# A change to a kernel

A Trainium2 kernel in raw Bass. Each change is traced through the code before it is run; then its result is given, and at the end why.

## The inputs

From the reference program:

~~~python
kernel_name = 'mk_conv_seq_d1_conv_nchw256_4bc06a'
_drawn_inputs = setup_inputs
def setup_inputs(seed: int = 0):
    np.random.seed(seed)
    _w = jnp.asarray
    def _rec_inputs():
        import jax
        import jax.numpy as jnp
        _gk = jax.random.key(seed)
        x = 7.22e-05 + 1 * jax.random.normal(jax.random.fold_in(_gk, 1), (32, 256, 32, 32), jnp.float32)
        return x
    x = _rec_inputs()
    def _L0_conv_setup():
        import jax, jax.numpy as jnp
        import numpy as np
        T_FRAME = 8
        BN_EPS = 1e-05
        def _conv1x1(x_flat, w, b):
            return jnp.einsum('oc,ncp->nop', w, x_flat) + b[None, :, None]
        key = jax.random.key(seed)
        ks = jax.random.split(key, 9)
        N, C, H, W = (32, 256, 32, 32)
        scale = 1.0 / np.sqrt(C)
        return {'x': jax.random.normal(ks[0], (N, C, H, W), dtype=jnp.float32), 'w1': jax.random.normal(ks[1], (C, C), dtype=jnp.float32) * scale, 'b1': jax.random.normal(ks[2], (C,), dtype=jnp.float32) * 0.01, 'w2': jax.random.normal(ks[3], (C, C), dtype=jnp.float32) * scale, 'b2': jax.random.normal(ks[4], (C,), dtype=jnp.float32) * 0.01, 'w0': jax.random.normal(ks[5], (C, C), dtype=jnp.float32) * scale, 'b0': jax.random.normal(ks[6], (C,), dtype=jnp.float32) * 0.01, 'gamma': jax.random.normal(ks[7], (C,), dtype=jnp.float32) * 0.1 + 1.0, 'beta': jax.random.normal(ks[8], (C,), dtype=jnp.float32) * 0.01}
    _L0_conv_all = _L0_conv_setup()
    _L0_conv_in = {k: v for k, v in _L0_conv_all.items() if k in ('w1', 'b1', 'w2', 'b2', 'w0', 'b0', 'gamma', 'beta', )}
    del _L0_conv_all
    return {
        "x": x,
        "L0_conv_w1": _L0_conv_in["w1"],
        "L0_conv_b1": _L0_conv_in["b1"],
        "L0_conv_w2": _L0_conv_in["w2"],
        "L0_conv_b2": _L0_conv_in["b2"],
        "L0_conv_w0": _L0_conv_in["w0"],
        "L0_conv_b0": _L0_conv_in["b0"],
        "L0_conv_gamma": _L0_conv_in["gamma"],
        "L0_conv_beta": _L0_conv_in["beta"],
    }
def setup_inputs(seed=0):
    import zlib
    import numpy as np
    out = dict(_drawn_inputs(seed))
    spreads = {}
    factors = {'L0_conv_b1': 8.0, 'L0_conv_b2': 8.0, 'L0_conv_b0': 8.0, 'L0_conv_beta': 8.0}
    for name, (base, spread) in spreads.items():
        noise = np.random.default_rng([zlib.crc32(name.encode()), seed]).standard_normal(out[name].shape)
        drawn = base * np.exp(spread * noise) if base else spread * noise
        out[name] = jnp.asarray(drawn.astype(out[name].dtype))
    for name, factor in factors.items():
        out[name] = (out[name] * factor).astype(out[name].dtype)
    return out
~~~

## The kernel

This version passes the check below. Parts that the changes do not touch are left out, as marked.

~~~python
from contextlib import ExitStack
import numpy as np
import concourse.bass as bass
from concourse import mybir
from concourse.alu_op_type import AluOpType as ALU
ACT = mybir.ActivationFunctionType
F32 = mybir.dt.float32
F32R = mybir.dt.float32r
AX_X = mybir.AxisListType.X
P = 128
T = 8
SBUF_START = 16640
EPS = 1e-5
STEPS = T - 1
STRIPS = 8
SLOTS = STEPS * STRIPS
BLOCK = 32
CARRY = 4
LAG = 8
HEAD = 12
XRING = 3
LAST = 2
STAGES = 2
N_STRIP = SLOTS
N_PAIR = SLOTS // 4
N_Z = 2 * STEPS
N_VAL = 4 * T
N_SPLIT = 2 * T
N_OUT = 4 * T
CARRIED = 16 * 16
def nth(v, per_video, index):
    return v * per_video + (index + 1)
def values_of_slot(k, last=False):
    step, strip = divmod(k, STRIPS)
    if k == SLOTS - 1:
        return [] if last else [4 * T + j for j in range(4)]
    if step < 2:
        return [4 * (step + 1) + j for j in range(4)] if strip == STRIPS - 1 else []
    return [4 * (step + 1) + 2 * (strip - 4) + j for j in range(2)] if strip in (4, 5) else []
def nth_by_two(v, per_video, index):
    assert per_video % 2 == 0 and index % 2 == 1
    return (v * (per_video // 2) + (index + 1) // 2) * 2
def units_of_slot(k):
    units = [("scores", k)]
    step, strip = divmod(k, STRIPS)
    if strip == STRIPS - 1:
        units += [("z", 2 * (step + 1) + m) for m in range(2)]
    units += [("values", index) for index in values_of_slot(k)]
    return units
BUFFERS = 3
UNITS = [u for k in range(SLOTS) for u in units_of_slot(k)]
assert len(UNITS) % BUFFERS == 0
BUFFER = {u: n % BUFFERS for n, u in enumerate(UNITS)}
def before_in_buffer(unit):
    n = UNITS.index(unit) - BUFFERS
    kind, index = UNITS[n]
    return (kind, index) if n >= 0 else (kind, index - {"scores": N_STRIP, "z": N_Z, "values": N_VAL}[kind])
def out_quarter(k):
    step, eighth = divmod(k - LAG, STRIPS)
    return step, eighth // 4, eighth % 4 // 2, eighth % 2 == 1
def out_tiles(k):
    step, half, m, _ = out_quarter(k)
    if step == 0:
        return [(f, 4 * half + 2 * m + f) for f in range(2)]
    if step > 0:
        return [(step + 1, 4 * (step + 1) + 2 * half + m)]
    frame = step + 1 + STEPS
    return [(frame, 4 * frame + 2 * half + m - N_OUT)]
def conv_attention_norm(nc, x, w1, b1, w2, b2, w0, b0, gamma, beta, out):
    N, C, H, W = x.shape
    HW = H * W
    VIDEOS = N // T
    assert C == 2 * P and HW == STRIPS * P and N % T == 0
    SCALE = float(C) ** -0.5
    CW = C + 2
    HALF = HW // 2
    x_d = x.rearrange("n (c p) h w -> n p c (h w)", p=P)
    out_d = out.rearrange("n (c p) h w -> n p c (h w)", p=P)
    attended_d = nc.dram_tensor("attended", (N, P, 2, HW), F32, kind="Internal").ap()
    with ExitStack() as ctx:
        def sem(name):
            return ctx.enter_context(nc.semaphore(name))
        places = {}
        top = [SBUF_START]
        def sb(name, shape, dt, at=None):
            size = int(np.prod(shape[1:])) * 4
            places[name] = top[0] if at is None else at
            if at is None:
                top[0] += -(-size // 32) * 32
            return nc.alloc_sbuf_tensor_at(name, shape, dt, offset=places[name])
        def psum(name, shape):
            return ctx.enter_context(nc.psum_tensor(name, shape, F32))
        stats = sb("stats", [P, 2, 2 * N, 6], F32)
# ... lines 94 to 106 left out
        scores_done = sem("scores_done")
# ... lines 108 to 112 left out
        flipped = sem("flipped")
        carried = [sem(f"carried{i}") for i in range(2)]
# ... lines 115 to 119 left out
        z_done = sem("z_done")
        z_hi = sem("z_hi")
        z_split = sem("z_split")
        values_done = sem("values_done")
# ... lines 124 to 126 left out
        out_copied = sem("out_copied")
        stats_done = sem("stats_done")
        out_stored = [sem(f"out_stored{i}") for i in range(STAGES)]
# ... lines 130 to 133 left out
        Q = sb("Q", [P, 2, P // BLOCK, 2, STRIPS, BLOCK], F32)
        turned = sb("turned", [P, 2 * P // BLOCK, STRIPS, BLOCK], F32)
        probs = sb("probs", [P, HW], F32)
        stage = sb("stage", [P, STAGES, HALF], F32)
# ... lines 138 to 152 left out
        xh, xl = xs[:, :, 0], xs[:, :, 1]
        zh, zl = zs[:, 0], zs[:, 1]
        vh, vl = vs[:, :, 0], vs[:, :, 1]
        ph, pl = ps[:, :, 0], ps[:, :, 1]
        sp = [psum(f"sp{i}", [P, 2, HALF]) for i in range(BUFFERS)]
        op = [psum(f"op{i}", [P, HALF]) for i in range(2)]
        FRAME = 2 * HW * 4
        homes = [("xs", 0), ("xs", 2), ("vs", 0), ("xs", 4), ("zs", 0), ("Q", 0), ("ps", 0), ("ps", 2)]
        RING = len(homes)
        ROUNDS = N // RING
        assert N % RING == 0
        pairs = [sb(f"pair{i}", [P, 2, 2, HW], F32, at=places[name] + k * FRAME) for i, (name, k) in enumerate(homes)]
        moments = sb("moments", [P, 2, 2], F32)
        varied = sb("varied", [P, 2], F32)
        root = sb("root", [P, 2], F32)
        guess = sb("guess", [P, 2], F32)
        error = sb("error", [P, 2], F32)
        gain = sb("gain", [P, 2], F32)
        offset = sb("offset", [P, 2], F32)
        chain = sem("chain")
        var_ready = sem("var_ready")
        root_ready = sem("root_ready")
        affine_ready = sem("affine_ready")
        pair_loaded = [sem(f"pair_loaded{i}") for i in range(RING)]
        pair_scaled = sem("pair_scaled")
        pair_summed = sem("pair_summed")
        pair_stored = [sem(f"pair_stored{i}") for i in range(RING)]
        w1_s, w2_s, w0_s = [sb(name, [P, 2, C], F32, at=places["Q"] + n * 2 * C * 4)
                            for n, name in enumerate(("w1_s", "w2_s", "w0_s"))]
        def strip_blocks(parts, k):
            first = k % 2 + 8 * (k // 2 % 2)
            return parts[:, first:first - k % 2 + 8:2]
        def strip_of(parts, k):
            blocks = parts.shape[1]
            first = k % 2 + (8 * (k // 2 % 2) if blocks == HALF // BLOCK else 0)
            return parts[:, first:first - k % 2 + 8:2].rearrange("p i j s -> p i (j s)")
        def last_strip(k):
            unit = ("z", 2 * STEPS + k % 2)
            return sp[BUFFER[unit]][:].rearrange("p a (j q) -> p (a j) q", q=P)
        def arrival(k):
            return turned[:] if k // 2 % 2 == 0 else strips_landing[:, (k // 4) % 2]
        landing = sb("landing", [P, XRING, 2, 2, HW], F32, at=places["xs"])[:, :, 1]
        strips_landing = sb("strips_landing", list(ps.shape), F32, at=places["ps"])[:, :, 1]
        def span(a, b):
            return slice(a * P, b * P)
        with nc.Block() as block:
            @block.gpsimd
            def _(pool):
                nc.gpsimd.memset(ident[:], 0.0).then_inc(ident_zero, 1)
                pool.wait_ge(ident_zero, 1)
                nc.gpsimd.affine_select(out=ident[:], in_=ident[:], compare_op=ALU.not_equal, fill=1.0,
                                        base=0, pattern=[[-1, P]], channel_multiplier=1).then_inc(ident_ready, 1)
                def turned_lo_of(v, k):
                    half = (k // 4) % 2
                    pool.wait_ge(turned_hi, nth(v, N_STRIP, k))
                    nc.gpsimd.tensor_tensor(strip_of(pl[:, half], k), strip_of(arrival(k), k),
                                            strip_of(ph[:, half].bitcast(F32), k), ALU.subtract
                                            ).then_inc(turned_split, 1)
                for k in range(CARRY, HEAD):
                    turned_lo_of(0, k - CARRY)
                with pool.Fori(0, VIDEOS - 1) as v:
                    for k in range(HEAD, SLOTS):
                        turned_lo_of(v, k - CARRY)
                    for k in range(HEAD):
                        turned_lo_of(v + 1, k - CARRY)
                for k in range(HEAD, SLOTS + CARRY - LAST):
                    turned_lo_of(VIDEOS - 1, k - CARRY)
            @block.sync
            def _(sp_):
                for dst, src in ((w1_s, w1), (w2_s, w2)):
                    sp_.dma_start(dst[:], src.rearrange("(t p) c -> p t c", p=P)).then_inc(products_loaded, 16)
                sp_.dma_start(w0_s[:], w0.rearrange("(t p) c -> p t c", p=P)).then_inc(weights_loaded, 16)
                with nc.allow_non_contiguous_dma(reason="columns of 256 numbers"):
                    for dst, src in ((b1_c, b1), (b2_c, b2)):
                        sp_.dma_start(dst[:], src.rearrange("(t p) -> p t", p=P)).then_inc(weights_loaded, 16)
                    sp_.dma_start(landing[:, 0], x_d[0]).then_inc(x_loaded, 16)
                    for dst, src in ((b0_c, b0), (gamma_c, gamma), (beta_c, beta)):
                        sp_.dma_start(dst[:], src.rearrange("(t p) -> p t", p=P)).then_inc(columns_loaded, 16)
                def load_x(v, frame):
                    sp_.dma_start(landing[:, frame % T % XRING], x_d[v * T + frame]).then_inc(x_loaded, 16)
                def carry(v, k):
                    sp_.wait_ge(flipped, nth(v, N_STRIP, k))
                    if k // 2 % 2 == 0 and not (isinstance(v, int) and nth(v, N_STRIP, k - 4) <= 0):
                        sp_.wait_ge(turned_split, nth_by_two(v, N_STRIP, k - 4))
                    to = arrival(k)
                    base = to.shape[1] - 2 * P // BLOCK if k // 2 % 2 else 0
                    for i in range(P // BLOCK):
                        for j in range(P // BLOCK):
                            sp_.dma_start(
                                to[BLOCK * j:BLOCK * (j + 1), base + 2 * i:base + 2 * i + 2],
                                Q[BLOCK * i:BLOCK * (i + 1), k // 2 % 2, j]).then_inc(carried[k // 2 % 2], 16)
                def load_pair(n, i):
                    sp_.dma_start(pairs[i][:, 0], attended_d[n]).then_inc(pair_loaded[i], 16)
                    sp_.dma_start(pairs[i][:, 1], x_d[n]).then_inc(pair_loaded[i], 16)
                def slot(v, k, first=False, last=False, tail=False):
                    step, strip = divmod(k, STRIPS)
                    if not tail:
                        if k % 4 == 1:
                            carry(v, k)
                    _, half, m, second = out_quarter(k)
                    if second and not (first and k < LAG):
                        for frame, tile in out_tiles(k):
                            n = v * T + (frame if tile >= 0 else frame - T)
                            sp_.wait_ge(out_copied, nth(v, N_OUT, tile))
                            sp_.dma_start(attended_d[n][:, m, half * HALF:(half + 1) * HALF],
                                          stage[:, tile % STAGES, :]).then_inc(out_stored[tile % STAGES], 16)
                    if k == SLOTS - 5 and not last and not tail:
                        sp_.wait_ge(x_hi, nth(v, N_SPLIT, 2 * 7))
                        load_x(v, T)
                    if strip == STRIPS - 1 and not (last and step == STEPS - 1) and not tail:
                        sp_.wait_ge(z_done, nth(v, N_Z, 2 * (step + 1) + 1))
                        load_x(v, step + 2 if step < STEPS - 1 else T + 1)
                    if k % 4 == 3 and not tail and not (last and k >= SLOTS - LAST):
                        carry(v, k)
                sp_.wait_ge(x_hi, 1)
                load_x(0, 1)
                for k in range(HEAD):
                    slot(0, k, first=True)
                with sp_.Fori(0, VIDEOS - 1) as v:
                    for k in range(HEAD, SLOTS):
                        slot(v, k)
                    for k in range(HEAD):
                        slot(v + 1, k)
                end = VIDEOS - 1
                left = {
                    STRIPS * 6: [(0, [(z_done, nth(end, N_Z, 2 * 6 + 1))])],
                    SLOTS - 2: [(1, [(values_done, nth(end, N_VAL, 4 * 7 + 3))])],
                    SLOTS: [(2, [(out_done, nth(end, N_OUT, 4 * 6 + 3))]),
                            (3, [(scores_done, VIDEOS * N_STRIP)]), (4, [])],
                    SLOTS + 1: [(5, [(carried[0], VIDEOS * N_PAIR * CARRIED),
                                     (carried[1], (VIDEOS * N_PAIR - 1) * CARRIED)])],
                    SLOTS + 4: [(6, [(out_done, nth(end, N_OUT, 4 * 7 + 1))]), (7, [])],
                }
                for k in range(HEAD, SLOTS + LAG):
                    if k < SLOTS:
                        slot(end, k, last=True)
                    else:
                        slot(VIDEOS, k - SLOTS, tail=True)
                    if k == STRIPS * 6:
                        for s in out_stored:
                            sp_.wait_ge(s, 16 * end * N_OUT // STAGES)
                    for i, waits in left.get(k, []):
                        for done, count in waits:
                            sp_.wait_ge(done, count)
                        load_pair(i, i)
                for s in out_stored:
                    sp_.wait_ge(s, 16 * VIDEOS * N_OUT // STAGES)
                with sp_.Fori(1, ROUNDS) as g:
                    for i in range(RING):
                        sp_.wait_ge(pair_stored[i], 16 * g)
                        load_pair(g * RING + i, i)
            @block.tensor
            def _(pe):
                def product(outs, weights, movings, start=True, stop=True):
                    n = len(weights)
                    for c, (w_hi, w_lo) in enumerate(weights):
                        for w, part in ((w_hi, 0), (w_hi, 1), (w_lo, 0)):
                            for h, o in enumerate(outs):
                                mm = nc.tensor.matmul(o, w, movings[c][h][part],
                                                      start=start and c == 0 and part == 0 and w is w_hi,
                                                      stop=stop and c == n - 1 and w is w_lo)
                    return mm
# ... lines 315 to 333 left out
                def wait_buffer(v, unit):
                    kind, index = before_in_buffer(unit)
                    if kind == "scores":
                        if not (isinstance(v, int) and nth(v, N_STRIP, index) <= 0):
                            pe.wait_ge(exp_done, nth(v, N_STRIP, index))
                    elif kind == "z":
                        pe.wait_ge(z_split, nth(v, N_Z, index))
                    else:
                        pe.wait_ge(values_split, nth(v, N_VAL, index))
                def scores(v, k):
                    step, strip = divmod(k, STRIPS)
                    key = max(step - 1, 0) % XRING
                    wait_buffer(v, ("scores", k))
                    if strip == 0:
                        pe.wait_ge(z_split, nth(v, N_Z, 2 * step + 1))
                    a = span(strip, strip + 1)
                    halves = [slice(h * HALF, (h + 1) * HALF) for h in range(2)]
                    product([sp[BUFFER["scores", k]][:, h, :] for h in range(2)],
                            [(zh[:, c, a], zl[:, c, a]) for c in range(2)],
                            [[(xh[:, key, c, s], xl[:, key, c, s]) for s in halves] for c in range(2)]
                            ).then_inc(scores_done, 1)
                def make_z(v, frame):
                    for m in range(2):
                        index = 2 * frame + m
                        q = frame % STEPS % XRING
                        wait_buffer(v, ("z", index))
                        pe.wait_ge(x_split, nth(v, N_SPLIT, 2 * (frame if frame < STEPS else T) + 1))
                        halves = [slice(h * HALF, (h + 1) * HALF) for h in range(2)]
                        product([sp[BUFFER["z", index]][:, h, :] for h in range(2)],
                                [(mh[:, c, span(m, m + 1)], ml[:, c, span(m, m + 1)]) for c in range(2)],
                                [[(xh[:, q, c, s], xl[:, q, c, s]) for s in halves] for c in range(2)]
                                ).then_inc(z_done, 1)
                def make_values(v, indices):
                    for index in indices:
                        frame, j = divmod(index, 4)
                        q = frame % T % XRING
                        wait_buffer(v, ("values", index))
                        pe.wait_ge(x_split, nth(v, N_SPLIT, 2 * frame + 1))
                        for i in range(2):
                            a = span(2 * j + i, 2 * j + i + 1)
                            mm = product([sp[BUFFER["values", index]][:, i, 0:CW]],
                                         [(xh[:, q, c, a], xl[:, q, c, a]) for c in range(2)],
                                         [[(wvh[:, c, :], wvl[:, c, :])] for c in range(2)])
                        mm.then_inc(values_done, 1)
                def turn_last(k):
                    pe.wait_ge(probs_done, VIDEOS * N_STRIP - SLOTS + k + 1)
                    wait_buffer(VIDEOS - 1, ("z", 2 * STEPS + k % 2))
                    for j in range(STRIPS):
                        tr = nc.tensor.transpose(last_strip(k)[:, j, :], probs[:, span(j, j + 1)], ident[:])
                    tr.then_inc(last_turned, 1)
                def attend(v, k, last=False):
                    step, half, m, second = out_quarter(k)
                    for frame, tile in out_tiles(k):
                        if not second:
                            if m == 0:
                                if last and k == LAG - 4:
                                    pe.wait_ge(turned_split, VIDEOS * N_STRIP - LAST)
                                    pe.wait_ge(last_split, LAST)
                                else:
                                    pe.wait_ge(turned_split, nth(v, N_STRIP, STRIPS * step + 4 * half + 3))
                                pe.wait_ge(values_split, nth(v, N_VAL, 4 * (step + 1) + 3 if step >= 0 else -1))
                            if not (isinstance(v, int) and nth(v, N_OUT, tile - 2) <= 0):
                                pe.wait_ge(out_copied, nth(v, N_OUT, tile - 2))
                        gs = range(4 * second, 4 * second + 4)
                        mm = product([op[tile % 2][:].rearrange("p (n s) -> p n s", s=BLOCK)],
# ... lines 399 to 402 left out
                        if second:
                            mm.then_inc(out_done, 1)
                def slot(v, k, first=False, last=False):
                    step, strip = divmod(k, STRIPS)
                    scores(v, k)
                    if strip == STRIPS - 1 and not (last and step == STEPS - 1):
                        make_z(v, step + 1)
                    if last and k == SLOTS - 1:
                        turn_last(k - 1)
                    if not (first and k < LAG):
                        attend(v, k)
                    make_values(v, values_of_slot(k, last))
# ... lines 415 to 431 left out
            def _(act):
                def split_x(v, frame, c):
                    q = frame % T % XRING
                    act.wait_ge(x_loaded, 16 * nth(v, T, frame))
                    nc.scalar.activation(xh[:, q, c, :], landing[:, q, c, :], ACT.Copy).then_inc(x_hi, 1)
                def values_hi_of(v, indices):
                    for index in indices:
                        frame, j = divmod(index, 4)
                        act.wait_ge(values_done, nth(v, N_VAL, index))
                        nc.scalar.activation(vh[:, frame % 2, 2 * j:2 * j + 2, :],
                                             sp[BUFFER["values", index]][:, :, 0:C],
                                             ACT.Copy).then_inc(values_hi, 1)
                def z_hi_of(v, index):
                    for m in range(2):
                        act.wait_ge(z_done, nth(v, N_Z, index + m))
                        nc.scalar.activation(zh[:, m, :], sp[BUFFER["z", index + m]][:].rearrange("p a b -> p (a b)"),
                                             ACT.Identity, bias=u_c[:, m:m + 1]).then_inc(z_hi, 1)
                def turned_hi_of(v, k):
                    act.wait_ge(carried[k // 2 % 2], CARRIED * nth(v, N_PAIR, k // 4))
                    if k % 4 == 0 and not (isinstance(v, int) and v == 0 and k + CARRY - 1 < LAG):
                        act.wait_ge(out_done, nth(v, N_OUT, out_tiles(k + CARRY - 1)[-1][1]))
                    nc.scalar.activation(strip_of(ph[:, (k // 4) % 2], k), strip_of(arrival(k), k), ACT.Copy
                                         ).then_inc(turned_hi, 1)
                def copy_out(v, k):
                    _, _, m, second = out_quarter(k)
                    if second:
                        for _, tile in out_tiles(k):
                            act.wait_ge(out_done, nth(v, N_OUT, tile))
                            if not (isinstance(v, int) and nth(v, N_OUT, tile - STAGES) <= 0):
                                act.wait_ge(out_stored[tile % STAGES],
                                            16 * (v * (N_OUT // STAGES) + (tile - tile % STAGES) // STAGES))
                                act.wait_ge(stats_done, nth(v, N_OUT, tile - STAGES))
                            for r in range(2):
                                copy = nc.scalar.activation(
                                    stage[:, tile % STAGES, span(2 * r, 2 * r + 2)].rearrange(
                                        "p (k i s) -> p i k s", k=2, s=BLOCK),
                                    op[tile % 2][:, span(2 * r, 2 * r + 2)].rearrange(
                                        "p (i k s) -> p i k s", k=2, s=BLOCK),
                                    ACT.Identity, bias=b0_c[:, m:m + 1])
                            copy.then_inc(out_copied, 1)
                def slot(v, k, first=False, last=False):
                    step, strip = divmod(k, STRIPS)
                    if strip in (1, 2):
                        split_x(v, step + 1, strip - 1)
                    if k in (SLOTS - 3, SLOTS - 2) and not last:
                        split_x(v, T, k - (SLOTS - 3))
                    act.wait_ge(shift_done, nth(v, N_STRIP, k))
                    if last and k == SLOTS - 1:
                        act.wait_ge(last_turned, 1)
                    elif not (first and k < 1):
                        act.wait_ge(flipped, nth(v, N_STRIP, k - 1))
                    nc.scalar.activation(probs[:], sp[BUFFER["scores", k]][:].rearrange("p a b -> p (a b)"),
                                         ACT.Exp, bias=shift[:, k % 2:k % 2 + 1],
                                         accum_out=total[:, k % 2:k % 2 + 1]).then_inc(exp_done, 1)
                    if strip == STRIPS - 1 and not (last and step == STEPS - 1):
                        z_hi_of(v, 2 * (step + 1))
                    if k % 4 == 2 and not (first and k < CARRY):
                        turned_hi_of(v, k - CARRY)
                        turned_hi_of(v, k - CARRY + 1)
                    if not (first and k < LAG):
                        copy_out(v, k)
                    values_hi_of(v, values_of_slot(k, last))
                    if k % 4 == 0 and not (first and k < CARRY):
                        turned_hi_of(v, k - CARRY)
                        turned_hi_of(v, k - CARRY + 1)
                for c in range(2):
                    split_x(0, 0, c)
                act.wait_ge(prep_mm, 1)
                nc.scalar.activation(mh[:], sp[0][:, :, 0:C], ACT.Copy, scale=SCALE).then_inc(prep_hi, 1)
                nc.scalar.activation(wvh[:, :, 0:C], sp[1][:, :, 0:C], ACT.Copy).then_inc(prep_hi, 1)
                z_hi_of(-1, 2 * STEPS)
                values_hi_of(-1, values_of_slot(SLOTS - 1))
                act.wait_ge(columns_loaded, 16 * 3)
                for k in range(HEAD):
                    slot(0, k, first=True)
# ... lines 507 to 513 left out
                for k in range(LAG):
                    if k == 0:
                        turned_hi_of(VIDEOS, -4)
                        turned_hi_of(VIDEOS, -3)
                        for n in range(LAST):
                            act.wait_ge(last_turned, n + 1)
                            nc.scalar.activation(strip_blocks(ph[:, 1], SLOTS - LAST + n),
                                                 last_strip(n).rearrange("p j (i s) -> p i j s", s=BLOCK), ACT.Copy
                                                 ).then_inc(last_hi, 1)
                    copy_out(VIDEOS, k)
                act.wait_ge(var_ready, 1)
                nc.scalar.activation(root[:], varied[:], ACT.Sqrt).then_inc(root_ready, 1)
                act.wait_ge(affine_ready, 1)
                def scale(n, i, g):
                    act.wait_ge(pair_loaded[i], 32 * (g + 1))
                    for c in range(2):
                        nc.scalar.activation(pairs[i][:, 0, c, :], pairs[i][:, 0, c, :], ACT.Identity,
                                             bias=offset[:, c:c + 1], scale=gain[:, c:c + 1]).then_inc(pair_scaled, 1)
                def store(n, i):
                    act.wait_ge(pair_summed, 2 * (n + 1))
                    act.dma_start(out_d[n], pairs[i][:, 0]).then_inc(pair_stored[i], 16)
                scale(0, 0, 0)
                for i in range(1, RING):
                    scale(i, i, 0)
                    store(i - 1, i - 1)
                with act.Fori(1, ROUNDS) as g:
                    for i in range(RING):
                        store(g * RING + i - 1, (i - 1) % RING)
                        scale(g * RING + i, i, g)
                store(N - 1, RING - 1)
                for i in range(RING):
                    act.wait_ge(pair_stored[i], 16 * ROUNDS)
            @block.vector
            def _(dve):
                nc.vector.memset(wvh[:, :, CW - 1:CW].bitcast(F32), 0.0)
                nc.vector.memset(wvl[:, :, CW - 1:CW].bitcast(F32), 0.0)
                def split_x(v, frame, c):
                    q = frame % T % XRING
                    dve.wait_ge(x_hi, nth(v, N_SPLIT, 2 * frame + c))
                    nc.vector.tensor_tensor(xl[:, q, c, :], landing[:, q, c, :], xh[:, q, c, :].bitcast(F32),
                                            ALU.subtract).then_inc(x_split, 1)
                def values_lo_of(v, indices):
                    for index in indices:
                        frame, j = divmod(index, 4)
                        values = sp[BUFFER["values", index]]
                        dve.wait_ge(values_hi, nth(v, N_VAL, index))
                        nc.vector.tensor_scalar(r_all[:, frame % T, 2 * j:2 * j + 2], values[:, :, C], r_bias[:], None,
                                                ALU.add)
                        nc.vector.tensor_tensor(vl[:, frame % 2, 2 * j:2 * j + 2, :], values[:, :, 0:C],
                                                vh[:, frame % 2, 2 * j:2 * j + 2, :].bitcast(F32),
                                                ALU.subtract).then_inc(values_split, 1)
                def z_lo_of(v, index):
                    for m in range(2):
                        dve.wait_ge(z_hi, nth(v, N_Z, index + m))
                        nc.vector.scalar_tensor_tensor(
                            out=zl[:, m, :], in0=sp[BUFFER["z", index + m]][:].rearrange("p a b -> p (a b)"),
                            scalar=u_c[:, m:m + 1], in1=zh[:, m, :].bitcast(F32), op0=ALU.add,
                            op1=ALU.subtract).then_inc(z_split, 1)
                def statistics(v, k):
                    _, half, m, second = out_quarter(k)
                    if second:
                        for frame, tile in out_tiles(k):
                            n = (v * T + (frame if tile >= 0 else frame - T)) * 2 + half
                            dve.wait_ge(out_copied, nth(v, N_OUT, tile))
                            nc.vector.bn_stats(stats[:, m, n, :], stage[:, tile % STAGES, :]).then_inc(stats_done, 1)
                def slot(v, k, first=False, last=False):
                    step, strip = divmod(k, STRIPS)
                    two = slice(k % 2, k % 2 + 1)
                    r = r_all[:, step, strip:strip + 1]
                    dve.wait_ge(scores_done, nth(v, N_STRIP, k))
                    nc.vector.tensor_reduce(negmax[:, two], sp[BUFFER["scores", k]][:].rearrange("p a b -> p (a b)"),
                                            AX_X, ALU.max, negate=True).then_inc(max_done, 1)
                    if strip == 0:
                        dve.wait_ge(values_split, nth(v, N_VAL, 4 * step + 3))
                    dve.wait_ge(max_done, nth(v, N_STRIP, k))
                    nc.vector.scalar_tensor_tensor(out=shift[:, two], in0=negmax[:, two], scalar=r, in1=r,
                                                   op0=ALU.subtract, op1=ALU.add).then_inc(shift_done, 1)
                    dve.wait_ge(exp_done, nth(v, N_STRIP, k))
                    nc.vector.reciprocal(inverse[:, two], total[:, two]).then_inc(recip_done, 1)
                    dve.wait_ge(recip_done, nth(v, N_STRIP, k))
                    nc.vector.tensor_scalar(probs[:], probs[:], inverse[:, two], None, ALU.mult).then_inc(probs_done, 1)
                    if last and k >= SLOTS - LAST:
                        statistics(v, k)
                        return
                    dve.wait_ge(probs_done, nth(v, N_STRIP, k))
                    if not (isinstance(v, int) and nth(v, N_PAIR, k // 4 - 1) <= 0):
                        dve.wait_ge(carried[k // 2 % 2], CARRIED * nth(v, N_PAIR, k // 4 - 1))
                    nc.vector.transpose(Q[:, k // 2 % 2, :, k % 2].rearrange("p jj j s -> p j jj s"), probs[:]
                                        ).then_inc(flipped, 1)
                    if strip == STRIPS - 1 and not (last and step == STEPS - 1):
                        z_lo_of(v, 2 * (step + 1))
                    if not (first and k < LAG):
                        statistics(v, k)
                    values_lo_of(v, values_of_slot(k, last))
                    if strip in (1, 2):
                        split_x(v, step + 1, strip - 1)
                    if k in (SLOTS - 3, SLOTS - 2) and not last:
                        split_x(v, T, k - (SLOTS - 3))
                for c in range(2):
                    split_x(0, 0, c)
                dve.wait_ge(prep_mm, 1)
                nc.vector.tensor_scalar(u_c[:], op[0][:, 0:2], SCALE, None, ALU.mult)
                nc.vector.tensor_scalar(r_bias[:], op[0][:, 4:5], SCALE, None, ALU.mult)
                for j in range(2):
                    nc.vector.tensor_scalar(wvh[:, j, C:C + 1], op[0][:, 2 + j:3 + j], SCALE, None, ALU.mult
                                            ).then_inc(prep_hi, 1)
                dve.wait_ge(prep_hi, 4)
                for j in range(2):
                    nc.vector.scalar_tensor_tensor(out=wvl[:, j, C:C + 1], in0=op[0][:, 2 + j:3 + j], scalar=SCALE,
# ... lines 623 to 638 left out
                for n in range(LAST):
                    dve.wait_ge(last_hi, n + 1)
                    nc.vector.tensor_tensor(strip_blocks(pl[:, 1], SLOTS - LAST + n),
                                            last_strip(n).rearrange("p j (i s) -> p i j s", s=BLOCK),
# ... lines 643 to 647 left out
                def link(ins):
                    links[0] += 1
                    ins.then_inc(chain, 1)
                    dve.wait_ge(chain, links[0])
                dve.wait_ge(columns_loaded, 16 * 3)
                dve.wait_ge(stats_done, VIDEOS * N_OUT)
                for c in range(2):
                    link(nc.vector.bn_aggr(moments[:, c, :], stats[:, c, :, :].rearrange("p n s -> p (n s)")))
                nc.vector.tensor_scalar(varied[:], moments[:, :, 1], EPS, None, ALU.add).then_inc(var_ready, 1)
                dve.wait_ge(root_ready, 1)
                link(nc.vector.reciprocal(guess[:], root[:]))
                for _ in range(2):
                    link(nc.vector.tensor_tensor(error[:], guess[:], guess[:], ALU.mult))
                    link(nc.vector.tensor_tensor(error[:], error[:], varied[:], ALU.mult))
                    link(nc.vector.tensor_scalar(error[:], error[:], -0.5, 1.5, ALU.mult, ALU.add))
                    link(nc.vector.tensor_tensor(guess[:], guess[:], error[:], ALU.mult))
                link(nc.vector.tensor_tensor(gain[:], guess[:], gamma_c[:], ALU.mult))
                link(nc.vector.tensor_tensor(error[:], gain[:], moments[:, :, 0], ALU.mult))
                nc.vector.tensor_tensor(offset[:], beta_c[:], error[:], ALU.subtract).then_inc(affine_ready, 1)
                with dve.Fori(0, ROUNDS) as g:
                    for i in range(RING):
                        for c in range(2):
                            dve.wait_ge(pair_scaled, 2 * (g * RING + i) + c + 1)
                            nc.vector.tensor_tensor(pairs[i][:, 0, c, :], pairs[i][:, 0, c, :], pairs[i][:, 1, c, :],
                                                    ALU.add).then_inc(pair_summed, 1)
_INS = ["x", "L0_conv_w1", "L0_conv_b1", "L0_conv_w2", "L0_conv_b2", "L0_conv_w0", "L0_conv_b0", "L0_conv_gamma",
        "L0_conv_beta"]
def kernel(**inputs):
    import numpy as _np
# ... lines 677 to 681 left out
    for name in _INS:
        a = _np.ascontiguousarray(inputs[name])
        arrays[f"in_{name}_dram"] = a
        args.append(nc.dram_tensor(f"in_{name}_dram", a.shape, _mybir.dt.from_np(a.dtype), kind="ExternalInput").ap())
    y = nc.dram_tensor("out_0_dram", inputs["x"].shape, _mybir.dt.float32, kind="ExternalOutput").ap()
# ... lines 687 to 690 left out
~~~

## The check

Each version is built for the chip and then run in the instruction-level simulator with its race detector on. The run must end, and the outputs must be finite and agree with the reference within bounds. A version can fail by a data race, a semaphore race, a deadlock, NaN or inf, wrong values, a read of memory that it has not written, or a refusal by the build. The simulator fills memory that was never written with NaN and refuses most reads of bytes that still belong to an earlier tile.

## Change 1, to the kernel above

~~~diff
--- before.py
+++ after.py
@@ -162,6 +162,18 @@
         ROUNDS = N // RING
         assert N % RING == 0
         pairs = [sb(f"pair{i}", [P, 2, 2, HW], F32, at=places[name] + k * FRAME) for i, (name, k) in enumerate(homes)]
+        first_frames = [N - 2, N - 1, 0, N - 3, 1, 2, 3, 4]
+        SHIFT = sum(n >= N - 3 for n in first_frames)
+        def frame_of(g, i):
+            return first_frames[i] if isinstance(g, int) and g == 0 else g * RING + i - SHIFT
+        def loads_of(g, i):
+            return 2 * (g + 1) - {0: 2, 1: 2, 3: 1}.get(i, 0)
+        def kept_at(v, tile):
+            left = VIDEOS * N_OUT - nth(v, N_OUT, tile) if isinstance(v, int) else N_OUT
+            return 1 if left < 4 else 0 if left < 8 else None
+        def out_place(v, tile, half, m):
+            i = kept_at(v, tile)
+            return stage[:, tile % STAGES, :] if i is None else pairs[i][:, 0, m, half * HALF:(half + 1) * HALF]
         moments = sb("moments", [P, 2, 2], F32)
         varied = sb("varied", [P, 2], F32)
         root = sb("root", [P, 2], F32)
@@ -174,6 +186,7 @@
         root_ready = sem("root_ready")
         affine_ready = sem("affine_ready")
         pair_loaded = [sem(f"pair_loaded{i}") for i in range(RING)]
+        x_rebuilt = sem("x_rebuilt")
         pair_scaled = sem("pair_scaled")
         pair_summed = sem("pair_summed")
         pair_stored = [sem(f"pair_stored{i}") for i in range(RING)]
@@ -215,8 +228,19 @@
                         turned_lo_of(v, k - CARRY)
                     for k in range(HEAD):
                         turned_lo_of(v + 1, k - CARRY)
+                def rebuild_x(i, done, count):
+                    pool.wait_ge(done, count)
+                    q = homes[i][1] // 2
+                    for c in range(2):
+                        nc.gpsimd.tensor_tensor(pairs[i][:, 1, c, :], xh[:, q, c, :].bitcast(F32),
+                                                xl[:, q, c, :].bitcast(F32), ALU.add).then_inc(x_rebuilt, 1)
                 for k in range(HEAD, SLOTS + CARRY - LAST):
+                    if k == STRIPS * 6:
+                        rebuild_x(0, z_done, nth(VIDEOS - 1, N_Z, 2 * 6 + 1))
                     turned_lo_of(VIDEOS - 1, k - CARRY)
+                    if k == SLOTS - 1:
+                        rebuild_x(1, values_done, nth(VIDEOS - 1, N_VAL, 4 * 7 + 3))
+                rebuild_x(3, scores_done, VIDEOS * N_STRIP)
             @block.sync
             def _(sp_):
                 for dst, src in ((w1_s, w1), (w2_s, w2)):
@@ -241,28 +265,30 @@
                             sp_.dma_start(
                                 to[BLOCK * j:BLOCK * (j + 1), base + 2 * i:base + 2 * i + 2],
                                 Q[BLOCK * i:BLOCK * (i + 1), k // 2 % 2, j]).then_inc(carried[k // 2 % 2], 16)
-                def load_pair(n, i):
+                def load_pair(n, i, x=True):
                     sp_.dma_start(pairs[i][:, 0], attended_d[n]).then_inc(pair_loaded[i], 16)
-                    sp_.dma_start(pairs[i][:, 1], x_d[n]).then_inc(pair_loaded[i], 16)
-                def slot(v, k, first=False, last=False, tail=False):
+                    if x:
+                        sp_.dma_start(pairs[i][:, 1], x_d[n]).then_inc(pair_loaded[i], 16)
+                def slot(v, k, first=False, last=False):
                     step, strip = divmod(k, STRIPS)
-                    if not tail:
-                        if k % 4 == 1:
-                            carry(v, k)
+                    if k % 4 == 1:
+                        carry(v, k)
                     _, half, m, second = out_quarter(k)
                     if second and not (first and k < LAG):
                         for frame, tile in out_tiles(k):
+                            if kept_at(v, tile) is not None:
+                                continue
                             n = v * T + (frame if tile >= 0 else frame - T)
                             sp_.wait_ge(out_copied, nth(v, N_OUT, tile))
                             sp_.dma_start(attended_d[n][:, m, half * HALF:(half + 1) * HALF],
                                           stage[:, tile % STAGES, :]).then_inc(out_stored[tile % STAGES], 16)
-                    if k == SLOTS - 5 and not last and not tail:
+                    if k == SLOTS - 5 and not last:
                         sp_.wait_ge(x_hi, nth(v, N_SPLIT, 2 * 7))
                         load_x(v, T)
-                    if strip == STRIPS - 1 and not (last and step == STEPS - 1) and not tail:
+                    if strip == STRIPS - 1 and not (last and step == STEPS - 1):
                         sp_.wait_ge(z_done, nth(v, N_Z, 2 * (step + 1) + 1))
                         load_x(v, step + 2 if step < STEPS - 1 else T + 1)
-                    if k % 4 == 3 and not tail and not (last and k >= SLOTS - LAST):
+                    if k % 4 == 3 and not (last and k >= SLOTS - LAST):
                         carry(v, k)
                 sp_.wait_ge(x_hi, 1)
                 load_x(0, 1)
@@ -275,32 +301,27 @@
                         slot(v + 1, k)
                 end = VIDEOS - 1
                 left = {
-                    STRIPS * 6: [(0, [(z_done, nth(end, N_Z, 2 * 6 + 1))])],
-                    SLOTS - 2: [(1, [(values_done, nth(end, N_VAL, 4 * 7 + 3))])],
                     SLOTS: [(2, [(out_done, nth(end, N_OUT, 4 * 6 + 3))]),
-                            (3, [(scores_done, VIDEOS * N_STRIP)]), (4, [])],
+                            (4, [(scores_done, VIDEOS * N_STRIP)])],
                     SLOTS + 1: [(5, [(carried[0], VIDEOS * N_PAIR * CARRIED),
-                                     (carried[1], (VIDEOS * N_PAIR - 1) * CARRIED)])],
+                                     (carried[1], (VIDEOS * N_PAIR - 1) * CARRIED)]),
+                                (3, [(x_rebuilt, 6)])],
                     SLOTS + 4: [(6, [(out_done, nth(end, N_OUT, 4 * 7 + 1))]), (7, [])],
                 }
                 for k in range(HEAD, SLOTS + LAG):
                     if k < SLOTS:
                         slot(end, k, last=True)
-                    else:
-                        slot(VIDEOS, k - SLOTS, tail=True)
-                    if k == STRIPS * 6:
+                    if k == SLOTS:
                         for s in out_stored:
-                            sp_.wait_ge(s, 16 * end * N_OUT // STAGES)
+                            sp_.wait_ge(s, 16 * (VIDEOS * N_OUT - 8) // STAGES)
                     for i, waits in left.get(k, []):
                         for done, count in waits:
                             sp_.wait_ge(done, count)
-                        load_pair(i, i)
-                for s in out_stored:
-                    sp_.wait_ge(s, 16 * VIDEOS * N_OUT // STAGES)
+                        load_pair(frame_of(0, i), i, x=i != 3)
                 with sp_.Fori(1, ROUNDS) as g:
                     for i in range(RING):
                         sp_.wait_ge(pair_stored[i], 16 * g)
-                        load_pair(g * RING + i, i)
+                        load_pair(frame_of(g, i), i)
             @block.tensor
             def _(pe):
                 def product(outs, weights, movings, start=True, stop=True):
@@ -453,17 +474,20 @@
                     nc.scalar.activation(strip_of(ph[:, (k // 4) % 2], k), strip_of(arrival(k), k), ACT.Copy
                                          ).then_inc(turned_hi, 1)
                 def copy_out(v, k):
-                    _, _, m, second = out_quarter(k)
+                    _, half, m, second = out_quarter(k)
                     if second:
                         for _, tile in out_tiles(k):
                             act.wait_ge(out_done, nth(v, N_OUT, tile))
-                            if not (isinstance(v, int) and nth(v, N_OUT, tile - STAGES) <= 0):
+                            place = out_place(v, tile, half, m)
+                            if kept_at(v, tile) is not None:
+                                act.wait_ge(x_rebuilt, 2 * kept_at(v, tile) + m + 1)
+                            elif not (isinstance(v, int) and nth(v, N_OUT, tile - STAGES) <= 0):
                                 act.wait_ge(out_stored[tile % STAGES],
                                             16 * (v * (N_OUT // STAGES) + (tile - tile % STAGES) // STAGES))
                                 act.wait_ge(stats_done, nth(v, N_OUT, tile - STAGES))
                             for r in range(2):
                                 copy = nc.scalar.activation(
-                                    stage[:, tile % STAGES, span(2 * r, 2 * r + 2)].rearrange(
+                                    place[:, span(2 * r, 2 * r + 2)].rearrange(
                                         "p (k i s) -> p i k s", k=2, s=BLOCK),
                                     op[tile % 2][:, span(2 * r, 2 * r + 2)].rearrange(
                                         "p (i k s) -> p i k s", k=2, s=BLOCK),
@@ -524,23 +548,27 @@
                 act.wait_ge(var_ready, 1)
                 nc.scalar.activation(root[:], varied[:], ACT.Sqrt).then_inc(root_ready, 1)
                 act.wait_ge(affine_ready, 1)
-                def scale(n, i, g):
-                    act.wait_ge(pair_loaded[i], 32 * (g + 1))
+                act.wait_ge(out_copied, VIDEOS * N_OUT)
+                def scale(g, i):
+                    if not (isinstance(g, int) and loads_of(g, i) == 0):
+                        act.wait_ge(pair_loaded[i], 16 * loads_of(g, i))
                     for c in range(2):
                         nc.scalar.activation(pairs[i][:, 0, c, :], pairs[i][:, 0, c, :], ACT.Identity,
                                              bias=offset[:, c:c + 1], scale=gain[:, c:c + 1]).then_inc(pair_scaled, 1)
-                def store(n, i):
-                    act.wait_ge(pair_summed, 2 * (n + 1))
-                    act.dma_start(out_d[n], pairs[i][:, 0]).then_inc(pair_stored[i], 16)
-                scale(0, 0, 0)
+                def store(g, i):
+                    act.wait_ge(pair_summed, 2 * (g * RING + i + 1))
+                    act.dma_start(out_d[frame_of(g, i)], pairs[i][:, 0]).then_inc(pair_stored[i], 16)
+                scale(0, 0)
                 for i in range(1, RING):
-                    scale(i, i, 0)
-                    store(i - 1, i - 1)
+                    scale(0, i)
+                    store(0, i - 1)
                 with act.Fori(1, ROUNDS) as g:
-                    for i in range(RING):
-                        store(g * RING + i - 1, (i - 1) % RING)
-                        scale(g * RING + i, i, g)
-                store(N - 1, RING - 1)
+                    store(g - 1, RING - 1)
+                    scale(g, 0)
+                    for i in range(1, RING):
+                        store(g, i - 1)
+                        scale(g, i)
+                store(ROUNDS - 1, RING - 1)
                 for i in range(RING):
                     act.wait_ge(pair_stored[i], 16 * ROUNDS)
             @block.vector
@@ -575,7 +603,7 @@
                         for frame, tile in out_tiles(k):
                             n = (v * T + (frame if tile >= 0 else frame - T)) * 2 + half
                             dve.wait_ge(out_copied, nth(v, N_OUT, tile))
-                            nc.vector.bn_stats(stats[:, m, n, :], stage[:, tile % STAGES, :]).then_inc(stats_done, 1)
+                            nc.vector.bn_stats(stats[:, m, n, :], out_place(v, tile, half, m)).then_inc(stats_done, 1)
                 def slot(v, k, first=False, last=False):
                     step, strip = divmod(k, STRIPS)
                     two = slice(k % 2, k % 2 + 1)
@@ -664,6 +692,7 @@
                 link(nc.vector.tensor_tensor(gain[:], guess[:], gamma_c[:], ALU.mult))
                 link(nc.vector.tensor_tensor(error[:], gain[:], moments[:, :, 0], ALU.mult))
                 nc.vector.tensor_tensor(offset[:], beta_c[:], error[:], ALU.subtract).then_inc(affine_ready, 1)
+                dve.wait_ge(x_rebuilt, 6)
                 with dve.Fori(0, ROUNDS) as g:
                     for i in range(RING):
                         for c in range(2):
~~~

### Trace

1. The diff in order.
 - `first_frames`, `SHIFT`, `frame_of`, `loads_of`, `kept_at` and `out_place` are new. They set frame order, load counts and the place of a finished tile.
 - Semaphore `x_rebuilt` is new.
 - Pool: `rebuild_x` for pairs 0, 1 and 3 reads `xh` and `xl` and writes `pairs[i][:, 1]`.
 - Sync: `load_pair` can skip x. The tail slots go, kept tiles are not stored, and pairs 0 and 1 are not loaded in round 0. Pair 3 waits on `x_rebuilt`, pair 4 takes the `scores_done` wait, and the `out_stored` wait moves to `k == SLOTS`.
 - ACT: `copy_out` writes `place`; `scale` and `store` take (g, i); there is a wait on `out_copied`.
 - DVE: `bn_stats` reads `out_place`; there is a wait `x_rebuilt >= 6`.

2. Addresses. FRAME is 2*1024*4 = 8192 bytes. A ring slot of `xs` is hi (one FRAME) then lo (one FRAME), since `xh, xl = xs[:, :, 0], xs[:, :, 1]`. Pair 0 at FRAME 0 is therefore slot 0, pair 1 at FRAME 2 is slot 1, and pair 3 at FRAME 4 is slot 2. In each, `[:, 0]` is xh and `[:, 1]` is xl. `q = homes[i][1] // 2` gives 0, 1, 2, which agrees.

3. Which frames sit there at the end? The slot is `frame % T % XRING`, so frames 0..7 go to 0,1,2,0,1,2,0,1. Slot 0 ends with frame 6, slot 1 with 7, slot 2 with 5. In the last video the loads of T and T+1 are suppressed by `not last`. `first_frames` holds N-2, N-1 and N-3 at i = 0, 1, 3: a match.

4. Does rebuild 0 overwrite xl while PE still needs frame 6? Its readers are values 24..27 (step 5, k=44 and 45), then z 12 and 13 at k=47. Scores in step 6 use key frame 5, slot 2. The wait is `z_done` at index 13, issued after the values on the in-order PE. DVE's split precedes z through `x_split`. All readers are covered.

5. Rebuild 1 waits `values_done` index 31, made at k=53. Frame 7 has no z and no scores. Rebuild 3 waits all 224 scores; frame 5's z and values come earlier on PE. The add runs in place, element for element, in SBUF with F32 operands starting at partition 0, legal for Pool. hi + lo gives x back within the precision of the split.

6. Could Pool's new waits deadlock? Rebuild 0 stands before `turned_lo_of(44)`, so strips up to 43 are already split. PE reaching z 13 at k=47 needs exp of earlier strips, and hence DVE's flips. The flip of 46 waits for the carry pair of 42 and 43. `carry(41)` waits `turned_split` of 37, and `attend` at 44 waits strip 39. None needs strip 44.

7. Rebuild 1 stands after `turned_lo_of(51)`. Values 31 need PE slot 53; DVE's flip of 53 waits for strips 48 and 49, whose `carry(49)` waits strip 45. Attend at k=52 needs strip 47. No cycle. Rebuild 3 follows `turned_lo_of(53)`, whose high part ACT makes in its tail at k == 0, before the first tail `copy_out`.

8. `kept_at` with VIDEOS=4. Last video, tiles 24..27: nth is 121..124, left is 7..4, giving pair 0 (frame 6). Tail with v=4, tiles -4..-1: nth is 125..128, left 3..0, giving pair 1 (frame 7). Tile 23 has left 8, giving None. For a register v, left is 32, giving None; that loop's `v + 1` reaches video 3 only for k < 12, none of them kept tiles.

9. ACT writes xh of slot 0 from k=49. Are xh's readers done? The wait `2 * kept_at + m + 1` is 1 or 2 for pair 0 and 3 or 4 for pair 1. Pool increments per channel c in that order, each after reading `xh[:, q, c]`. PE's reads precede through `z_done` or `values_done`. ACT's own `split_x` at k=49 and 50 writes slot 1, frame 7; pair 1 is written only in the tail, after `values_done`.

10. That wait replaces the `out_stored` and `stats_done` waits for kept tiles. Each kept tile has its own half and channel, so nothing earlier in that place awaits a store or a statistic. PE's reuse of `op` still waits `out_copied`, which every tile still increments.

11. DVE's `bn_stats` waits `out_copied` for the same tile and reads the same place. The tail call on DVE lies in left-out lines; the printed `statistics` handles v=4. ACT overwrites `pairs[0][:, 0]` in `scale` only after `affine_ready`, which DVE gives after `stats_done` 128. ACT reading its own copies is closed by `act.wait_ge(out_copied, VIDEOS * N_OUT)`.

12. Sync's removed waits. The old one at k=48 protected pair 0's load of frame 0, now gone. At k=56 the new one is 16*(128-8)//2 = 960 per stage: 120 stored tiles, 60 each. It is met by stores issued up to k=47 and covers frames 0..4 and 29 in `attended_d`. Frames 30 and 31 are never loaded from there.

13. Pair 2 keeps `out_done` 27. Pair 4 on `zs` formerly relied on pair 3's `scores_done`; it now carries that wait itself. Pair 3's load of xh slot 2 waits `x_rebuilt` 6, after scores and rebuild. Pairs 6 and 7 keep `out_done` tile 29: `ps` half 0 is four FRAMEs, hi and lo, and both pairs lie within it. Pool never waits for sync's loads at this point, so `x_rebuilt` 6 arrives.

14. Counts. `loads_of` at g=0: pairs 0 and 1 give 0 (skipped), pair 3 gives 1 (16), the others 2 (32). At g=1: 2, 3 and 4, so 32, 48 and 64. Issued: 32, 16+32, 32+32. Each full total is the only value awaited, and the next load waits `pair_stored`, so no partial DMA completion can meet it.

15. Frames. SHIFT is 3. Round 0 gives 30,31,0,29,1,2,3,4. Rounds 1..3 give 8g+i-3 = 5..28: all 32, each once. In the loop, `store(g - 1, RING - 1)` at g=1 gives frame 4, equal to `first_frames[7]`, with `pair_summed` 16. The last store gives 28. `isinstance` sends the register through the formula, which agrees there.

16. DVE's add reads `pairs[i][:, 1]` of pairs 0, 1 and 3: `dve.wait_ge(x_rebuilt, 6)` covers Pool's writes, and for later rounds `pair_loaded` reaches DVE through `pair_scaled`. No SBUF is added, and there is one more semaphore.

17. No fault was found. The riskiest access is ACT's copy of frames 6 and 7 into live xh ring slots, closed by `act.wait_ge(x_rebuilt, 2 * kept_at(v, tile) + m + 1)` behind Pool's `z_done` and `values_done` waits. The remaining risk lies in the left-out tail lines. The forecast is a pass.

Verdict before the run: it passes the check (chance of passing: 88 in 100).

### Result

The version failed with a data race.

~~~text
RaceCondition: Single-core race (core 0)
WRITE(strips_landing_94) without proper synchronization with prior op READ(ps_55) which is PE instruction #7736, but this WRITE is only synchronized with PE instructions through #7734. The current op is SDMA packets on HWDGE queue of SP (qSPDynamicHW) engines 0,1,2,3,4,5,6,7,8,9,10,11,12,13,14,15 (#1904 on engine 0).
Prior Instruction I-6505 :  PE Matmult out=[dt.float32@op1_set:[[512, 128], [1, 512]]] in=[dt.float32r@ps_55_set+4224:[[16384, 128], [256, 16], [1, 32]], dt.float32r@vs_54_set+1152:[[8192, 128], [1, 128]]] start_tensor_calc=False stop_tensor_calc=False tile_size=(128, 128) tile_position=(0, 0) 
Current Instruction I-1929 :  SP DMACopy wait:S[flipped]>=220 out=[dt.float32@strips_landing_94_set+6144:[[16384, 32], [1, 512]]] in=[dt.float32@Q_56_set+2048:[[4096, 32], [1, 512]]] queue=qSPDynamicHW mode=Copy oob_is_err=True cce_op=AluOpType.bypass single_packet=False ant_dge_precooked=False  update:S[carried1]+=16
~~~

## Trying a fix

The write is `carry(3, 51)`: `flipped` 220 = 168 + 52. It lands at `strips_landing` +6144, blocks 8 and 9 of half 0's low part. The read is at `ps` +4224, that low part at strip 4, with `vs` +1152 = 4*256 + 128: slot 51's `attend`, tile 25. `flipped` 52 proves only scores 51, which precede that `attend` on PE.

Before the change, sync's slot 51 awaited `out_copied` 122 ahead of `carry`, so ACT's copy, and hence `out_done`, came first. The new `continue` for kept tiles skips that wait along with the store; step 12 overlooks it. The repair must order `carry` after tile 25, so the wait moves above `continue`, as before. Among printed carries only 51 needs this: 49 and 53 write `turned`, 47 follows tile 23, 55 is dropped.

~~~diff
--- before.py
+++ after.py
@@ -277,8 +277,8 @@
                     if second and not (first and k < LAG):
                         for frame, tile in out_tiles(k):
+                            sp_.wait_ge(out_copied, nth(v, N_OUT, tile))
                             if kept_at(v, tile) is not None:
                                 continue
                             n = v * T + (frame if tile >= 0 else frame - T)
-                            sp_.wait_ge(out_copied, nth(v, N_OUT, tile))
                             sp_.dma_start(attended_d[n][:, m, half * HALF:(half + 1) * HALF],
                                           stage[:, tile % STAGES, :]).then_inc(out_stored[tile % STAGES], 16)
~~~

Sync again reaches `carry(3, 51)` only after tile 25 is copied, which follows all its matmuls. The new risk is a cycle: that copy awaits `x_rebuilt` 2, from Pool's `rebuild_x(0)`. It stands before `turned_lo_of(44)` and needs only z 13 from slot 47, so strip 51's carry is not among its needs. Stores and counts stay as they were. Pair loads in the tail have waits of their own; a second hidden fault remains possible, though none was found. Chance of passing: 88 in 100.

The patched version passed the check.

The pass confirms that this wait closes the reported race and starts no deadlock; the patched version was not run on a chip. It cures the fault and keeps the change whole. The order is slightly wider than needed: `out_done` of tile 25 alone would free the buffer, whereas sync now awaits ACT's copies of tiles 24 to 27. Reading tile 25 from the matmul's offsets leans on left-out lines 399 to 402, and on the layouts of `ps` and `vs`, whose declarations are also left out.

## Why change 1 failed

A wait placed for one DMA also orders everything that its issuing engine issues later. Before the change the store's `sp_.wait_ge(out_copied, nth(v, N_OUT, tile))` so protected `carry`, which for odd `k // 2` waits only for `flipped` itself. A chip is exposed too: the Trainium skill says engines synchronize only through semaphores, and no other printed wait orders this pair. Whether the flip's latency would usually hide it is not run.

The trace in hindsight. Step 12, "Sync's removed waits", dealt with the old wait at k=48, the `out_stored` totals and the frames in `attended_d`. Step 1 had noted "kept tiles are not stored", yet no step listed the wait that goes with the skipped store. Step 10 weighed the waits dropped on ACT and step 11 the `out_copied` wait that DVE keeps; sync's dropped wait was passed over, as if it served only its own store.

Steps 6 and 7 followed carries for deadlock only, never for overwriting. Step 17 then placed the remaining risk in the left-out tail lines, while the fault lay in sync's printed `slot`.

To carry over. When a conditional skips an instruction, list the waits skipped with it and check each later instruction on that engine, here the next `carry`, for an access that only those waits ordered.
